# Splitting the mix of the two expert results over ScalarE, GpSimd and VectorE, with new lags and a denser schedule for the second chunk

A Trainium2 kernel in raw Bass, reviewed for correctness before it was run.

## The reference

~~~python
import numpy as np
import jax
import jax.numpy as jnp
def _softmax(x, axis=-1):
    return jax.nn.softmax(x, axis=axis)
def _gelu(x):
    return jax.nn.gelu(x, approximate=True)
def _silu(x):
    return jax.nn.silu(x)
def _sigmoid(x):
    return jax.nn.sigmoid(x)
def _layernorm(x, axis=-1, eps=1e-05):
    m = jnp.mean(x, axis=axis, keepdims=True)
    v = jnp.var(x, axis=axis, keepdims=True)
    return (x - m) / jnp.sqrt(v + eps)
def _scatter_add(tgt, idx, src, axis=0):
    return tgt.at[idx].add(src)
def _segment_sum(src, seg, n):
    return jax.ops.segment_sum(src, seg, n)
kernel_name = 'mk_seq_postln_d1_jaxref_r8_f984d6'
def setup_inputs(seed: int=0):
    np.random.seed(seed)
    _w = jnp.asarray
    def _L0_attn_setup():
        import jax, jax.numpy as jnp
        import numpy as np
        B, T, C = (2, 256, 128)
        NH = 16
        HD = C // NH
        def build_alibi_bias(n_head, max_len):
            slopes = jnp.arange(1, n_head + 1, dtype=jnp.float32) / n_head
            ar = jnp.arange(max_len, dtype=jnp.float32)
            return slopes[:, None, None] * (ar[None, None, :] - ar[None, :, None])
        key = jax.random.key(seed)
        ks = jax.random.split(key, 7)
        s = 0.02
        return {'x': jax.random.normal(ks[0], (B, T, C), dtype=jnp.float32), 'q_w': jax.random.normal(ks[1], (C, C), dtype=jnp.float32) * s, 'q_b': jnp.zeros((C,), dtype=jnp.float32), 'kv_w': jax.random.normal(ks[2], (C, 2 * C), dtype=jnp.float32) * s, 'kv_b': jnp.zeros((2 * C,), dtype=jnp.float32), 'o_w': jax.random.normal(ks[3], (C, C), dtype=jnp.float32) * s, 'o_b': jnp.zeros((C,), dtype=jnp.float32)}
    _L0_attn_in = _L0_attn_setup()
    def _L0_ffn_setup():
        import jax, jax.numpy as jnp
        import numpy as np
        TOP_K = 2
        def _ffn(x, gw, uw, dw):
            return jax.nn.silu(x @ gw.T) * (x @ uw.T) @ dw.T
        key = jax.random.key(seed)
        ks = jax.random.split(key, 8)
        w = lambda k, shape: jax.random.normal(k, shape, jnp.float32) * 0.02
        return dict(x=jax.random.normal(ks[0], (4, 256, 128), jnp.float32), gate_w=w(ks[1], (8, 128)), expert_gate=w(ks[2], (8, 352, 128)), expert_up=w(ks[3], (8, 352, 128)), expert_down=w(ks[4], (8, 128, 352)), shared_gate=w(ks[5], (352, 128)), shared_up=w(ks[6], (352, 128)), shared_down=w(ks[7], (128, 352)))
    _L0_ffn_in = _L0_ffn_setup()
    _d = {'L0_attn_x': _L0_attn_in['x'], 'L0_attn_q_w': _L0_attn_in['q_w'], 'L0_attn_q_b': _L0_attn_in['q_b'], 'L0_attn_kv_w': _L0_attn_in['kv_w'], 'L0_attn_kv_b': _L0_attn_in['kv_b'], 'L0_attn_o_w': _L0_attn_in['o_w'], 'L0_attn_o_b': _L0_attn_in['o_b'], 'L0_ffn_gate_w': _L0_ffn_in['gate_w'], 'L0_ffn_expert_gate': _L0_ffn_in['expert_gate'], 'L0_ffn_expert_up': _L0_ffn_in['expert_up'], 'L0_ffn_expert_down': _L0_ffn_in['expert_down'], 'L0_ffn_shared_gate': _L0_ffn_in['shared_gate'], 'L0_ffn_shared_up': _L0_ffn_in['shared_up'], 'L0_ffn_shared_down': _L0_ffn_in['shared_down']}
    _x0 = _d['L0_attn_x']
    _d['L0_attn_x'] = jax.random.normal(jax.random.fold_in(jax.random.key(seed), 1), (16, 512, 128), dtype=_x0.dtype)
    del _x0
    return _d
def reference(L0_attn_x, L0_attn_q_w, L0_attn_q_b, L0_attn_kv_w, L0_attn_kv_b, L0_attn_o_w, L0_attn_o_b, L0_ffn_gate_w, L0_ffn_expert_gate, L0_ffn_expert_up, L0_ffn_expert_down, L0_ffn_shared_gate, L0_ffn_shared_up, L0_ffn_shared_down):
    def _L0_attn_ref(x, q_w, q_b, kv_w, kv_b, o_w, o_b):
        import jax, jax.numpy as jnp
        import numpy as np
        B, T, C = (2, 256, 128)
        NH = 16
        HD = C // NH
        def build_alibi_bias(n_head, max_len):
            slopes = jnp.arange(1, n_head + 1, dtype=jnp.float32) / n_head
            ar = jnp.arange(max_len, dtype=jnp.float32)
            return slopes[:, None, None] * (ar[None, None, :] - ar[None, :, None])
        Bx, Tx, Cx = x.shape
        q = (x @ q_w + q_b).reshape(Bx, Tx, NH, HD).transpose(0, 2, 1, 3)
        kv = (x @ kv_w + kv_b).reshape(Bx, Tx, 2, NH, HD).transpose(2, 0, 3, 1, 4)
        k, v = (kv[0], kv[1])
        att = jnp.einsum('bhqd,bhkd->bhqk', q, k) * (1.0 / np.sqrt(HD))
        att = att + build_alibi_bias(NH, Tx)[None]
        causal = jnp.tril(jnp.ones((Tx, Tx), dtype=bool))
        att = jnp.where(causal[None, None], att, -jnp.inf)
        att = jax.nn.softmax(att, axis=-1)
        y = jnp.einsum('bhqk,bhkd->bhqd', att, v)
        y = y.transpose(0, 2, 1, 3).reshape(Bx, Tx, Cx)
        return y @ o_w + o_b
    def _L0_ffn_ref(x, gate_w, expert_gate, expert_up, expert_down, shared_gate, shared_up, shared_down):
        import jax, jax.numpy as jnp
        import numpy as np
        TOP_K = 2
        def _ffn(x, gw, uw, dw):
            return jax.nn.silu(x @ gw.T) * (x @ uw.T) @ dw.T
        B, S, H = x.shape
        xf = x.reshape(-1, H)
        T = xf.shape[0]
        E = expert_gate.shape[0]
        shared = _ffn(xf, shared_gate, shared_up, shared_down)
        logits = xf @ gate_w.T
        probs = jax.nn.softmax(logits, axis=-1)
        topw, topi = jax.lax.top_k(probs, TOP_K)
        topw = topw / (topw.sum(-1, keepdims=True) + 1e-20)
        comb = jnp.zeros((T, E), xf.dtype).at[jnp.arange(T)[:, None], topi].add(topw)
        def body(acc, ws):
            gw, uw, dw, wcol = ws
            return (acc + _ffn(xf, gw, uw, dw) * wcol[:, None], None)
        routed, _ = jax.lax.scan(body, jnp.zeros_like(xf), (expert_gate, expert_up, expert_down, comb.T))
        return (shared + routed).reshape(B, S, H)
    x = L0_attn_x
    x = _layernorm(x + _L0_attn_ref(x, L0_attn_q_w, L0_attn_q_b, L0_attn_kv_w, L0_attn_kv_b, L0_attn_o_w, L0_attn_o_b), axis=-1)
    x = _layernorm(x + _L0_ffn_ref(x, L0_ffn_gate_w, L0_ffn_expert_gate, L0_ffn_expert_up, L0_ffn_expert_down, L0_ffn_shared_gate, L0_ffn_shared_up, L0_ffn_shared_down), axis=-1)
    return x
_drawn_inputs = setup_inputs
def setup_inputs(seed=0):
    import zlib
    import numpy as np
    out = dict(_drawn_inputs(seed))
    spreads = {'L0_attn_q_b': (0.0, 0.8), 'L0_attn_kv_b': (0.0, 0.351), 'L0_attn_o_b': (0.0, 0.1)}
    factors = {'L0_attn_q_w': 8.0,
     'L0_ffn_gate_w': 8.0,
     'L0_ffn_expert_gate': 8.0,
     'L0_ffn_expert_up': 8.0,
     'L0_ffn_expert_down': 8.0,
     'L0_ffn_shared_gate': 5.908,
     'L0_ffn_shared_up': 5.853,
     'L0_ffn_shared_down': 5.877}
    for name, (base, spread) in spreads.items():
        noise = np.random.default_rng([zlib.crc32(name.encode()), seed]).standard_normal(out[name].shape)
        drawn = base * np.exp(spread * noise) if base else spread * noise
        out[name] = jnp.asarray(drawn.astype(out[name].dtype))
    for name, factor in factors.items():
        out[name] = (out[name] * factor).astype(out[name].dtype)
    return out
~~~

## The kernel before

This version passed the check below.

Parts that the change does not touch are left out, as marked.

~~~python
from contextlib import ExitStack
import concourse.bass as bass
import numpy as np
from concourse import mybir
F32 = mybir.dt.float32
BF16 = mybir.dt.bfloat16
F32R = mybir.dt.float32r
I32 = mybir.dt.int32
U16 = mybir.dt.uint16
ALU = mybir.AluOpType
ACT = mybir.ActivationFunctionType
AX = mybir.AxisListType
P = 128
B, T, C = 16, 512, 128
NH, HD = 16, 8
QT = T // P
NTILE = B * QT
QUAD = 4
NQUAD = NH // QUAD
UNITS = 10
SB, MB = 3, 3
SEQ_UNITS = NQUAD * UNITS
MAXB = 40
PARTS = 3
ROW_TILES, ROWS, SLOTS = 2, 64, 8
HALF_SLOTS, HALF_HEADS, HALF_BANKS = SLOTS // 2, NH // 2, 20
Q_PARTS = (0, 1, 2, 0, 1, 0)
K_PARTS = (0, 0, 0, 1, 1, 2)
ORDERS = ROWS // HD
LOADS = 2 * len(Q_PARTS) + 1
PROD = len(Q_PARTS)
EXTRA = (ORDERS - PROD) * HD
BIAS_ROWS = 4
MAX_AT_ROW = 0
BIAS_ROW = PARTS
CUT_ROW = BIAS_ROW + BIAS_ROWS
CUT = 64
STACKS = 3
STACK_ROWS_IN = 16 * (2 * (ORDERS - PROD) - 1)
VW = 32
SCALE = 1.0 / float(np.sqrt(HD))
NEG = -1.0e38
EPS = 1e-5
# ... lines 44 to 109 left out
KEY_TILES = (0, 1, 3, 2)
NEEDS = (QUAD, 2 * QUAD, 2 * QUAD, UNITS)
# ... lines 112 to 120 left out
DIAGONAL = (None, slice(0, 4, 3), slice(1, 4, 2))
MAX_AT = (30, 0, 10, 20)
PLACES = {
# ... lines 124 to 132 left out
FIRST_PLACES = {
# ... lines 134 to 144 left out
ROUTE_AT = 9
SCATTER_AT = (10, 13)
READERS = {
# ... lines 148 to 153 left out
STAGE = {"xt": 2, "q": 2, "k": 2, "qs": 2, "ks": 2, "qr": 2, "kr": 2, "v": 1, "ma": 1, "mra": 1, "mb": 0, "mrb": 0, "yn": -1, "o": -1, "ln0": -1, "ln1": -1, "ln2": -1, "ln3": -1, "x1t": -1, "lg": -1,
# ... lines 155 to 172 left out
NE = 8
F = 352
FCH = [(j, min(P, F - j)) for j in range(0, F, P)]
NCH = len(FCH)
TURN = 4
CHUNKS = 2
CT = NTILE // CHUNKS
GROUPS = CHUNKS * NE
CSLOT = 2 * CT + NE - 1
ZEROED = -(-CSLOT * CHUNKS // B) * B // CHUNKS
NSLOT = CHUNKS * CSLOT
RW = C + 1
# ... lines 185 to 281 left out
def attention(nc, io, dram, keep):
    with ExitStack() as ctx:
        def sb(name, shape, dt=F32):
            return ctx.enter_context(nc.sbuf_tensor(name, shape, dt))
        def ps(name, cols=T):
            return ctx.enter_context(nc.psum_tensor(name, [P, cols], F32))
        def sem(name):
            return ctx.enter_context(nc.semaphore(name))
# ... lines 290 to 339 left out
        S = {n: sem(n) for n in names}
        x_loaded = [S["x_loaded0"], S["x_loaded1"]]
        CONSTS, CONSTS_READY = 16 * 5, 7
# ... lines 343 to 351 left out
        with nc.Block() as block:
# ... lines 353 to 726 left out
            def _(dve):
# ... lines 728 to 735 left out
                def job(st, name):
# ... lines 737 to 746 left out
                    elif name in ("ma", "mb"):
                        half = "ab".index(name[1])
                        dve.wait_ge(S["m_high"], st.at(1 - half, 4, 2 * half + 1))
                        dve.scalar_tensor_tensor(mrest[:], misc[0:HALF_HEADS * QT, 0:P], -1.0, mparts[:, 0, :],
                                                 ALU.mult, ALU.subtract).then_inc(S["m_rest"], 1)
                    elif name in ("mra", "mrb"):
                        half = "ab".index(name[2])
# ... lines 754 to 757 left out
                    elif name[0] == "y" and name[1] != "n":
# ... lines 759 to 767 left out
                        dve.tensor_tensor(ynorm[:, i], view[:, :, 0:HD], rsum[:].unsqueeze(2).to_broadcast([P, NH, HD]),
                                          ALU.mult).then_inc(S["y_normed"], 1)
                    elif name == "o":
                        dve.wait_ge(S["o_ps"], st.at(-1, 1, 1))
# ... lines 772 to 774 left out
                        dve.tensor_tensor(x1_tiles[:].rearrange("p i c -> p (i c)"), misc[:],
                                          xres[:].rearrange("p i c -> p (i c)"), ALU.add).then_inc(S["z_ready"], 1)
                        dve.wait_ge(S["z_ready"], st.at(-1, 1, 1))
                        for i in range(QT):
# ... lines 779 to 825 left out
                    for g in range(NQUAD):
                        for item in plan("DVE", g, st.number):
                            if item.startswith("max") and st.has(max_stage(int(item[3:]))):
                                take_max(st, int(item[3:]))
                                at[0] += 1
                                route_some(st, at[0] - 1)
                            elif item in STAGE and has_job(st.number, item):
                                job(st, item)
                steps(dve, body)
def routing_constants():
    before = bf16_bits(np.triu(np.ones((P, P), np.float32), 1))
    rank = np.arange(NE, 0, -1, dtype=np.float32)
    slot_row = np.repeat(np.arange(NSLOT, dtype=np.float32) % CSLOT * P, NE - 1).reshape(NSLOT, NE - 1)
    token = np.arange(NTILE, dtype=np.float32)[None, :] % CT * P + np.arange(P, dtype=np.float32)[:, None]
    ids = np.stack([2 * token + 1, 2 * token + 2], axis=1)
    return before, rank, slot_row, ids
SHARED, ROUTED = "shared", "routed"
LOAD, TURNED, HIDDEN, DOWN = 5, 2, -2, -3
NORM_LAG = 7
MTURN = 8
HELD = 6
PARTED = NCH * CT // QT
KINDS = [SHARED] * PARTED + [ROUTED] * NSLOT + [SHARED] * PARTED
WHICH = [*range(PARTED), *range(NSLOT), *range(PARTED, 2 * PARTED)]
STEPS = range(-LOAD, len(KINDS) - DOWN + NORM_LAG + 14)
MIX = ((PARTED + CSLOT + 24, 3, 2), (PARTED + NSLOT + 6, 3, 4))
SPLIT_AT = 8
YTURN = 27
CHOOSE_AT = 17
WRITES_FROM = 21
LAST = {"yn": 0, "o": 2, "ln": 4, "lg": 6, "prefix": 10}
WRITES_A_STEP, NORM_TAKES, TOKENS_A_STEP = 1.55, 0.7, 0.92
def tile_at(at):
    return (KINDS[at], WHICH[at]) if 0 <= at < len(KINDS) else (None, None)
def part_at(at, parts):
    kind, n = tile_at(at)
    if kind != SHARED:
        return None, None
    group, part = divmod(n, NCH)
    return (group, part) if part in parts else (None, None)
def turns_at(step):
    return [(chunk, t) for chunk, (first, steps, turns) in enumerate(MIX)
            for t in range(-2, CT + NORM_LAG) if first + t * steps // turns == step]
def mixed_at(turn, lag):
    chunk, t = turn
    return chunk * CT + t - lag if 0 <= t - lag < CT else None
def quad_at(turn, lag):
    tile = mixed_at(turn, lag)
    return tile // QT if tile is not None and tile % QT == QT - 1 else None
def writes_by_step():
    room, tokens, results, plan = 0.0, 0, 0, {}
    for step in range(WRITES_FROM, len(KINDS) - DOWN):
        made = min(max(step + DOWN - PARTED + 1, 0), NSLOT)
        room = min(room + WRITES_A_STEP, 2.5) - NORM_TAKES * sum(quad_at(turn, 1) is not None for turn in turns_at(step))
        due = 2 * CT if step < PARTED else int(tokens_first + TOKENS_A_STEP * (step - PARTED + 1))
        now = [tokens, results]
        while room >= 1 and tokens < min(due, 2 * CT):
            tokens, room = tokens + 1, room - 1
        while room >= 1 and results < made:
            results, room = results + 1, room - 1
        if step == PARTED - 1:
            tokens_first = tokens
        plan[step] = (range(now[0], tokens), range(now[1], results))
        assert made - results < YTURN
    assert (tokens, results) == (2 * CT, NSLOT)
    return plan
def experts(nc, io, dram, keep):
    with ExitStack() as ctx:
        def sb(name, shape, dt=F32):
            return ctx.enter_context(nc.sbuf_tensor("e_" + name, shape, dt))
        def ps(name):
            return ctx.enter_context(nc.psum_tensor("e_" + name, [P, T], F32))
        def sem(name):
            return ctx.enter_context(nc.semaphore("e_" + name))
# ... lines 900 to 936 left out
        last_sum = sb("last_sum", [P, NH])
        last_y = sb("last_y", [P, QT, NH, HD])
        last_T = sb("last_T", [P, T])
        last_x = sb("last_x", [P, QT, C])
        last_stats = sb("last_stats", [P, QT, 6])
        last_mean = sb("last_mean", [P, QT, 2])
        last_var = sb("last_var", [P, QT])
        last_rstd = sb("last_rstd", [P, QT])
        half_eps = sb("half_eps", [P, 3, QT])
        gate_ps = [ps(f"gate_ps{n}") for n in range(2)]
        up_ps = [ps(f"up_ps{n}") for n in range(2)]
        x_ps = [ps(f"x_ps{n}") for n in range(2)]
        h_ps, y_ps = ps("h_ps"), ps("y_ps")
        group_ps = [h_ps, y_ps]
        names = """const_loaded experts_loaded const_set weight_kept weight_rest routed chosen prefix_ps prefix_kept placed places
            exponents exponents_done weighted experts_set ids_set x_scattered row_ready x_ready xT_kept xT_rest gate_ready up_ready
            silu_done hid_done h_ready hT_kept y_ready y_taken half_set mix_half mixed stats_taken aggregated stats_ready
            rstd_ready result_ready shift_ready last_loaded last_ps last_normed last_kept
            last_x_done last_rows_done last_xT_stored shared_rest group_kept group_rest group_ready group_taken""".split()
        S = {n: sem(n) for n in names}
        group_loaded = [sem(f"group_loaded{n}") for n in range(2)]
        xs_loaded = [sem(f"xs_loaded{n}") for n in range(TURN)]
        y_stored = [sem(f"y_stored{n}") for n in range(YTURN)]
        picked_in = [sem(f"picked_in{n}") for n in range(TURN)]
        out_stored = [sem(f"out_stored{n}") for n in range(TURN)]
        CONSTS, EXPERTS_IN = 16, 16 * 4
        def split_at(step):
            return divmod(step - SPLIT_AT, 2) if 0 <= step - SPLIT_AT < 2 * NE else None
        with nc.Block() as block:
            @block.vector
            def _(dve):
                for n in range(3):
                    dve.memset(hid[n][:, F:], 0.0).then_inc(S["const_set"], 1)
                def keep_rest(e, w):
                    dve.wait_ge(S["weight_kept"], 2 * ((e + 1) % (NE + 1)) + w + 1)
                    dve.tensor_tensor(w_in[:, e, w, 1, :], shared_in[:, w, :], w_in[:, e, w, 0, :].bitcast(F32),
                                      ALU.subtract).then_inc(S["shared_rest"], 1)
                def last_norm(i):
                    view = x_ps[i % 2][:].rearrange("p (h c) -> p h c", c=VW)
# ... lines 976 to 980 left out
                    dve.tensor_tensor(last_y[:, i], view[:, :, 0:HD], last_sum[:].unsqueeze(2).to_broadcast([P, NH, HD]),
                                      ALU.mult).then_inc(S["last_normed"], 1)
                def last_chain(step):
                    if step == LAST["o"]:
                        dve.wait_ge(S["last_ps"], QT + 2)
                        dve.wait_ge(S["last_rows_done"], 1)
                        dve.tensor_tensor(last_x[:].rearrange("p i c -> p (i c)"), x_ps[1][:],
                                          last_in[:].rearrange("p i c -> p (i c)"), ALU.add).then_inc(S["last_x_done"], 1)
                        dve.wait_ge(S["last_x_done"], 1)
                        for i in range(QT):
                            dve.bn_stats(last_stats[:, i, :], last_x[:, i, :]).then_inc(S["last_x_done"], 1)
                        dve.wait_ge(S["last_x_done"], 1 + QT)
                        for i in range(QT):
                            dve.bn_aggr(last_mean[:, i, :], last_stats[:, i, :]).then_inc(S["last_x_done"], 1)
                    elif step == LAST["ln"]:
                        dve.wait_ge(S["last_rows_done"], 3)
                        for i in range(QT):
                            dve.tensor_scalar(last_x[:, i, :], last_x[:, i, :], last_mean[:, i, 0:1], last_rstd[:, i:i + 1],
                                              ALU.subtract, ALU.mult).then_inc(S["last_x_done"], 1)
                    elif step == LAST["lg"]:
                        dve.wait_ge(S["last_ps"], QT + 4)
                        dve.tensor_copy(logits[:, last, :], x_ps[1][:, 0:QT * NE].rearrange("p (i e) -> p i e", e=NE)) \
                            .then_inc(S["last_x_done"], 1)
                        dve.wait_ge(S["last_x_done"], 2 + 3 * QT)
                for i in range(QT):
                    last_norm(i)
# ... lines 1007 to 1011 left out
                def weigh():
                    dve.wait_ge(S["exponents_done"], 2)
                    dve.tensor_reduce(norm[:], expo[:], AX.X, ALU.add).then_inc(S["weighted"], 1)
                    yield
                    dve.wait_ge(S["weighted"], 1)
                    dve.reciprocal(prob[0][:], norm[:]).then_inc(S["weighted"], 1)
                    yield
                    dve.wait_ge(S["weighted"], 2)
                    dve.tensor_tensor(prob[1][:], ratio[:], prob[0][:], ALU.mult).then_inc(S["weighted"], 1)
                    yield
                    dve.wait_ge(S["weighted"], 3)
                    dve.tensor_tensor(norm[:], prob[0][:], prob[1][:], ALU.add).then_inc(S["weighted"], 1)
                    yield
                    dve.wait_ge(S["weighted"], 4)
                    dve.tensor_scalar(norm[:], norm[:], 1e-20, None, ALU.add).then_inc(S["weighted"], 1)
                    yield
                    dve.wait_ge(S["weighted"], 5)
                    dve.reciprocal(norm[:], norm[:]).then_inc(S["weighted"], 1)
                    yield
                    dve.wait_ge(S["weighted"], 6)
                    for n in range(2):
                        dve.tensor_tensor(weight[n][:], prob[n][:], norm[:], ALU.mult).then_inc(S["weighted"], 1)
                    yield
                def choose_experts():
# ... lines 1036 to 1042 left out
                    dve.wait_ge(S["experts_set"], 2)
                    dve.tensor_reduce(expert_f[:], past[:], AX.X, ALU.add).then_inc(S["experts_set"], 1)
                    yield
                    dve.wait_ge(S["experts_set"], 3)
# ... lines 1047 to 1049 left out
                for step in STEPS:
                    last_chain(step)
                    kind, n = tile_at(step)
                    if kind:
# ... lines 1054 to 1058 left out
                        elif kind_before == SHARED:
                            dve.wait_ge(S["group_ready"], n_before + 1)
                        rows, cols = (slice(0, FCH[n % NCH][1]), T) if kind == SHARED else (slice(0, P), F)
                        dve.tensor_tensor(hid[step % len(hid)][rows, 0:cols], gate[step % 2][rows, 0:cols],
                                          up_ps[step % 2][rows, 0:cols], ALU.mult).then_inc(S["hid_done"], 1)
                    kind, n = tile_at(step + TURNED)
                    if kind == ROUTED:
# ... lines 1066 to 1069 left out
                        dve.tensor_scalar(row_i[:, n:n + 1], xs[:, n % TURN, C:RW], -1.0, None,
                                          ALU.add).then_inc(S["row_ready"], 1)
                    group, part = part_at(step + DOWN, (NCH - 1,))
                    if group is not None:
                        dve.wait_ge(S["group_ready"], NCH * (group + 1))
                        tiles = slice(group * QT, (group + 1) * QT)
                        dve.tensor_tensor(x1[:, tiles, 0:C], group_ps[group % 2][:].rearrange("p (i c) -> p i c", c=C),
                                          x1[:, tiles, 0:C], ALU.add).then_inc(S["group_taken"], 1)
                    if LAST["lg"] <= step < LAST["prefix"]:
                        for _ in range(3):
                            if next(route) == "top":
                                dve.wait_ge(S["routed"], 7)
                                dve.tensor_tensor(ratio[:], top[1][:], top[0][:], ALU.subtract).then_inc(S["exponents"], 1)
                    elif step == LAST["prefix"] + 1:
                        dve.wait_ge(S["prefix_ps"], 2)
                        dve.tensor_copy(prefix[:], x_ps[0][:]).then_inc(S["prefix_kept"], 1)
                        dve.wait_ge(S["prefix_kept"], 1)
                        next(route)
                    elif LAST["prefix"] + 1 < step < CHOOSE_AT:
                        for _ in range(3):
                            next(route, None)
                    elif CHOOSE_AT <= step < CHOOSE_AT + 5:
                        next(choosing, None)
                    elif step == PARTED + 4:
                        dve.tensor_tensor(expo[:], logits[:], top[0][:].unsqueeze(2).to_broadcast(by_expert),
                                          ALU.subtract).then_inc(S["exponents"], 1)
                    elif PARTED + 10 <= step < PARTED + 20:
                        next(weighing, None)
                    def add_choice(n, tile):
                        slot = tile % MTURN
                        dve.scalar_tensor_tensor(mixed[:, slot, :], picked[:, tile % TURN, n, :], weight[n][:, tile:tile + 1],
                                                 mixed[:, slot, :] if n else x1[:, tile, 0:C],
                                                 ALU.mult, ALU.add).then_inc(S["mixed" if n else "mix_half"], 1)
                    for turn in turns_at(step):
                        tile, tile_before = mixed_at(turn, 0), mixed_at(turn, 1)
                        if tile is not None:
                            if tile == 0:
                                dve.wait_ge(S["weighted"], 8)
                            dve.wait_ge(picked_in[tile % TURN], 16 * (tile // TURN + 1))
                            dve.wait_ge(S["group_taken"], tile // QT + 1)
                            if tile >= MTURN:
                                dve.wait_ge(S["result_ready"], tile - MTURN + 1)
                            add_choice(0, tile)
                        if tile_before is not None:
                            slot = tile_before % MTURN
                            dve.wait_ge(S["stats_taken"], tile_before + 1)
                            if tile_before >= MTURN and tile_before % QT == 0:
                                dve.wait_ge(S["shift_ready"], tile_before // QT - 1)
                            dve.bn_aggr(mean_var[:, slot, :], stats[:, slot, :]).then_inc(S["aggregated"], 1)
                        if tile is not None:
                            dve.wait_ge(S["mix_half"], tile + 1)
                            add_choice(1, tile)
                        if tile is not None:
                            dve.wait_ge(S["mixed"], tile + 1)
                            dve.bn_stats(stats[:, tile % MTURN, :], mixed[:, tile % MTURN, :]).then_inc(S["stats_taken"], 1)
            @block.sync
            def _(sp):
                for step in STEPS:
                    kind, n = tile_at(step + LOAD)
                    if kind == ROUTED:
                        slot = n % TURN
                        if n == CSLOT:
                            sp.wait_ge(S["x_scattered"], 32 * CT)
                        if n >= TURN:
                            sp.wait_ge(S["x_ready"], n + 1 - TURN)
                            sp.wait_ge(S["row_ready"], n + 1 - TURN)
                        chunk, first = divmod(n, CSLOT)
                        sp.dma_start(xs[:, slot, :], dram["x_sorted"][chunk][first * P:(first + 1) * P, :]).then_inc(xs_loaded[slot], 16)
                    group, part = part_at(step + LOAD, (0,))
                    if group is not None:
                        if group >= 2:
                            sp.wait_ge(S["group_rest"], group - 1)
                        if group == B - 1:
                            sp.wait_ge(S["last_xT_stored"], 16)
                        sp.dma_start(group_in[group % 2][:], dram["x1T"][group]).then_inc(group_loaded[group % 2], 16)
                    if step == STEPS[0]:
                        sp.dma_start(last_in[:], io["x"][B - 1].rearrange("(i p) c -> p i c", p=P)).then_inc(S["last_loaded"], 16)
                    if step == LAST["lg"] - 1:
                        sp.wait_ge(S["last_kept"], 2)
                        sp.dma_start(dram["x1T"][B - 1], last_T[:]).then_inc(S["last_xT_stored"], 16)
                    if step == 0:
                        sp.dma_start(slot_row[:], io["slot_row"].unsqueeze(0)).then_inc(S["const_loaded"], 16)
                    for turn in turns_at(step):
                        tile = mixed_at(turn, -2)
                        if tile is not None:
                            chunk, t = divmod(tile, CT)
                            if t == 0:
                                for slot in range(YTURN):
                                    sp.wait_ge(y_stored[slot], 16 * -(-((chunk + 1) * CSLOT - slot) // YTURN))
                            if tile >= TURN:
                                sp.wait_ge(S["mixed"], tile + 1 - TURN)
                            sp.dma_start(picked[:, tile % TURN, :, :], dram["y_tokens"][chunk][t * 2 * P:(t + 1) * 2 * P, :]
                                         .rearrange("(p n) c -> p n c", n=2)).then_inc(picked_in[tile % TURN], 16)
                        tile = mixed_at(turn, NORM_LAG)
                        if tile is not None:
                            sp.wait_ge(S["result_ready"], tile + 1)
                            sp.dma_start(dram["out"][tile * P:(tile + 1) * P, :], result[:, tile % TURN, :]).then_inc(out_stored[tile % TURN], 16)
                for slot in range(TURN):
                    sp.wait_ge(out_stored[slot], 16 * NTILE // TURN)
            @block.tensor
            def _(pe):
# ... lines 1171 to 1178 left out
                def last_chain(step):
# ... lines 1180 to 1188 left out
                    elif step == LAST["ln"]:
                        pe.wait_ge(S["last_x_done"], 1 + 3 * QT)
                        last_job(x_ps[0], [last_x[:, i, :] for i in range(QT)], "last_ps")
                    elif step == LAST["lg"] - 1:
# ... lines 1193 to 1207 left out
                for step in STEPS:
# ... lines 1209 to 1212 left out
                    if kind == SHARED:
                        group, part = divmod(n, NCH)
                        if step == 0:
                            pe.wait_ge(S["shared_rest"], 2)
                        pe.wait_ge(S["group_rest"], group + 1)
                        f0, fw = FCH[part]
                        for w, (bank, ready) in enumerate(banks):
# ... lines 1220 to 1242 left out
                    if kind == ROUTED:
# ... lines 1244 to 1247 left out
                        pe.wait_ge(xs_loaded[n % TURN], 16 * (n // TURN + 1))
                        pe.transpose(x_ps[n % 2][:, 0:P], xs[:, n % TURN, 0:C], ident[:]).then_inc(S["x_ready"], 1)
                    at = step + HIDDEN
                    kind, n = tile_at(at)
                    if kind:
                        pe.wait_ge(S["hid_done"], at + 1)
                    if kind == SHARED:
                        group, part = divmod(n, NCH)
                        if n == PARTED:
                            pe.wait_ge(S["hT_kept"], NSLOT)
                        elif n == PARTED + NCH:
                            pe.wait_ge(S["y_taken"], NSLOT)
                        if part == 0 and group >= 2:
                            pe.wait_ge(S["group_taken"], group - 1)
                        f0, fw = FCH[part]
                        for i in range(QT):
                            done = pe.matmul(group_ps[group % 2][:, i * P:(i + 1) * P], hid[at % len(hid)][0:fw, i * P:(i + 1) * P],
                                             shared_down[0:fw, part, :], start=part == 0 and i == 0, stop=part == NCH - 1,
                                             skip_group_check=True)
                        done.then_inc(S["group_ready"], 1)
                    elif kind == ROUTED:
                        if n == 0:
                            pe.wait_ge(S["group_taken"], CT // QT - 1)
                        else:
                            pe.wait_ge(S["hT_kept"], n)
# ... lines 1273 to 1277 left out
                    if kind == ROUTED:
                        e = expert(at)
                        if n == 0:
                            pe.wait_ge(S["group_taken"], CT // QT)
                        else:
                            pe.wait_ge(S["y_taken"], n)
# ... lines 1284 to 1291 left out
            def _(act):
# ... lines 1293 to 1297 left out
                for step in STEPS:
# ... lines 1299 to 1327 left out
                    if group is not None:
                        act.wait_ge(group_loaded[group % 2], 16 * (group // 2 + 1))
                        act.activation(group_x[group % 2][:, 0, :], group_in[group % 2][:], ACT.Copy).then_inc(S["group_kept"], 1)
                    kind, n = tile_at(step + HIDDEN)
                    if kind == ROUTED:
                        act.wait_ge(S["h_ready"], n + 1)
                        act.activation(hT[n % 2][:], h_ps[:, 0:NCH * P], ACT.Copy).then_inc(S["hT_kept"], 1)
                    if split_at(step):
                        act.wait_ge(S["experts_loaded"], EXPERTS_IN)
                        keep_high(*split_at(step))
                    kind, n = tile_at(step + DOWN)
                    if kind == ROUTED:
                        slot = n % YTURN
                        act.wait_ge(S["y_ready"], n + 1)
                        if n >= YTURN:
                            act.wait_ge(y_stored[slot], 16 * (n // YTURN))
                        act.activation(ys[:, slot, :], y_ps[:, 0:C], ACT.Copy).then_inc(S["y_taken"], 1)
                    for turn in turns_at(step):
                        tile = mixed_at(turn, NORM_LAG - 1)
                        if tile is not None:
                            act.wait_ge(S["shift_ready"], tile // QT + 1)
                            if tile >= TURN:
                                act.wait_ge(out_stored[tile % TURN], 16 * (tile // TURN))
                            slot = tile % MTURN
                            act.activation(result[:, tile % TURN, :], mixed[:, slot, :], ACT.Identity, bias=shifted[:, slot:slot + 1],
                                           scale=rstd[:, slot:slot + 1]).then_inc(S["result_ready"], 1)
            @block.gpsimd
            def _(pool):
                pool.memset(half_eps[:, 0, :], EPS).then_inc(S["half_set"], 1)
                pool.memset(half_eps[:, 1, :], -0.5).then_inc(S["half_set"], 1)
                pool.memset(half_eps[:, 2, :], 0.0).then_inc(S["half_set"], 1)
                pool.wait_ge(S["half_set"], 3)
                def keep_rest(e, w):
                    pool.wait_ge(S["weight_kept"], 2 * (e + 1) + w + 1)
                    pool.tensor_tensor(w_in[:, e, w, 1, :], raw[:, e, w, :], w_in[:, e, w, 0, :].bitcast(F32),
                                       ALU.subtract).then_inc(S["weight_rest"], 1)
                def last_chain(step):
                    if step == LAST["yn"]:
                        pool.wait_ge(S["last_loaded"], 16)
                        pool.tensor_tensor(last_in[:], last_in[:], keep["ob"][:].unsqueeze(1).to_broadcast([P, QT, C]),
                                           ALU.add).then_inc(S["last_rows_done"], 1)
                    elif step == LAST["o"]:
                        pool.wait_ge(S["last_x_done"], 1 + 2 * QT)
                        pool.tensor_tensor(last_var[:].unsqueeze(2), last_mean[:, :, 1:2], half_eps[:, 0, :].unsqueeze(2),
                                           ALU.add).then_inc(S["last_rows_done"], 1)
                        pool.wait_ge(S["last_rows_done"], 2)
                        pool.tensor_tensor(last_rstd[:], last_var[:], half_eps[:, 1, :],
                                           ALU.pow).then_inc(S["last_rows_done"], 1)
                    elif step == LAST["ln"]:
                        pool.wait_ge(S["last_x_done"], 1 + 3 * QT)
                        pool.tensor_copy(x1[:, last, 0:C], last_x[:]).then_inc(S["last_rows_done"], 1)
                        pool.wait_ge(S["last_rows_done"], 4)
                writes = writes_by_step()
                def scatter_tokens(n):
                    choice, t = divmod(n, CT)
                    if t == 0:
                        if choice == 0:
                            pool.wait_ge(S["places"], 1)
                        else:
                            pool.wait_ge(S["x_scattered"], 16 * CT)
                        pool.tensor_copy(x1[:, CT:NTILE, C:RW], keep["ids"][:, choice, CT:NTILE].unsqueeze(2)).then_inc(S["ids_set"], 1)
                        pool.wait_ge(S["ids_set"], choice + 1)
                    scatter(pool, keep, dram, 1, t, choice, S["x_scattered"])
# ... lines 1391 to 1395 left out
                                            out_offset=bass.IndirectOffsetOnAxis(ap=row_i[:, n:n + 1], axis=0),
                                            in_=ys[:, slot, :], in_offset=None, bounds_check=2 * CT * P - 1,
                                            oob_is_err=False).then_inc(y_stored[slot], 16)
                for step in STEPS:
                    last_chain(step)
                    if split_at(step):
                        keep_rest(*split_at(step))
                    group, part = part_at(step + TURNED, (0,))
                    if group is not None:
                        pool.wait_ge(S["group_kept"], group + 1)
                        pool.tensor_tensor(group_x[group % 2][:, 1, :], group_in[group % 2][:],
                                           group_x[group % 2][:, 0, :].bitcast(F32), ALU.subtract).then_inc(S["group_rest"], 1)
                    tokens, results = writes.get(step, ((), ()))
                    for n in tokens:
                        scatter_tokens(n)
                    for n in results:
                        scatter_result(n)
                    for turn in turns_at(step):
                        quad = quad_at(turn, 1)
                        if quad is not None:
                            four = slice(quad % 2 * QT, quad % 2 * QT + QT)
                            pool.wait_ge(S["aggregated"], QT * (quad + 1))
                            pool.tensor_tensor(var_eps[:, four].unsqueeze(2), mean_var[:, four, 1:2], half_eps[:, 0, :].unsqueeze(2),
                                               ALU.add).then_inc(S["stats_ready"], 1)
                            pool.tensor_tensor(minus_mean[:, four].unsqueeze(2), half_eps[:, 2, :].unsqueeze(2), mean_var[:, four, 0:1],
                                               ALU.subtract).then_inc(S["stats_ready"], 1)
                            pool.wait_ge(S["stats_ready"], 2 * quad + 2)
                            if quad >= 2:
                                pool.wait_ge(S["result_ready"], QT * (quad - 1))
                            pool.tensor_tensor(rstd[:, four], var_eps[:, four], half_eps[:, 1, :],
                                               ALU.pow).then_inc(S["rstd_ready"], 1)
                            pool.wait_ge(S["rstd_ready"], quad + 1)
                            pool.tensor_tensor(shifted[:, four], minus_mean[:, four], rstd[:, four],
                                               ALU.mult).then_inc(S["shift_ready"], 1)
_INPUTS = {"x": "L0_attn_x", "q_w": "L0_attn_q_w", "q_b": "L0_attn_q_b", "kv_w": "L0_attn_kv_w", "kv_b": "L0_attn_kv_b",
           "o_w": "L0_attn_o_w", "o_b": "L0_attn_o_b", "gate_w": "L0_ffn_gate_w", "expert_gate": "L0_ffn_expert_gate",
           "expert_up": "L0_ffn_expert_up", "expert_down": "L0_ffn_expert_down", "shared_gate": "L0_ffn_shared_gate",
# ... lines 1433 to 1450 left out
def build(nc, io):
    dram = {"out": io["out"],
            "x_sorted": [nc.dram_tensor(f"x_sorted{c}", (ZEROED * P, RW), F32).ap() for c in range(CHUNKS)],
            "x1T": nc.dram_tensor("x1T_all", (B, P, T), F32).ap(),
            "y_tokens": [nc.dram_tensor(f"y_tokens{c}", (2 * CT * P, C), F32).ap() for c in range(CHUNKS)]}
    with ExitStack() as ctx:
        def sb(name, shape, dt=F32):
            return ctx.enter_context(nc.sbuf_tensor(name, shape, dt))
# ... lines 1459 to 1473 left out
def kernel(**inputs):
# ... lines 1475 to 1478 left out
    io = {n: nc.dram_tensor("in_" + n, a.shape, mybir.dt.from_np(a.dtype), kind="ExternalInput").ap()
          for n, a in arrays.items()}
    io["out"] = nc.dram_tensor("out", (B * T, C), F32, kind="ExternalOutput").ap()
# ... lines 1482 to 1485 left out
~~~

## The change

The mix of each token tile took two fused multiply-adds on VectorE. The second result is now scaled in place by ScalarE, GpSimd adds the residual to it, and VectorE is left with one `scalar_tensor_tensor` per tile, one turn later. The statistics and the norm move back by one turn (`NORM_LAG = 8`), and the write planner charges GpSimd for its new work. With VectorE relieved, the second chunk's mix runs at three tiles per two steps instead of four per three, to shorten the tail.

~~~diff
--- before.py
+++ after.py
@@ -840,22 +840,22 @@
     ids = np.stack([2 * token + 1, 2 * token + 2], axis=1)
     return before, rank, slot_row, ids
 SHARED, ROUTED = "shared", "routed"
 LOAD, TURNED, HIDDEN, DOWN = 5, 2, -2, -3
-NORM_LAG = 7
+NORM_LAG = 8
 MTURN = 8
 HELD = 6
 PARTED = NCH * CT // QT
 KINDS = [SHARED] * PARTED + [ROUTED] * NSLOT + [SHARED] * PARTED
 WHICH = [*range(PARTED), *range(NSLOT), *range(PARTED, 2 * PARTED)]
 STEPS = range(-LOAD, len(KINDS) - DOWN + NORM_LAG + 14)
-MIX = ((PARTED + CSLOT + 24, 3, 2), (PARTED + NSLOT + 6, 3, 4))
+MIX = ((PARTED + CSLOT + 24, 3, 2), (PARTED + NSLOT + 6, 2, 3))
 SPLIT_AT = 8
 YTURN = 27
 CHOOSE_AT = 17
 WRITES_FROM = 21
 LAST = {"yn": 0, "o": 2, "ln": 4, "lg": 6, "prefix": 10}
-WRITES_A_STEP, NORM_TAKES, TOKENS_A_STEP = 1.55, 0.7, 0.92
+WRITES_A_STEP, NORM_TAKES, HALF_TAKES, TOKENS_A_STEP = 1.55, 0.7, 0.3, 0.92
 def tile_at(at):
     return (KINDS[at], WHICH[at]) if 0 <= at < len(KINDS) else (None, None)
 def part_at(at, parts):
     kind, n = tile_at(at)
@@ -875,9 +875,10 @@
 def writes_by_step():
     room, tokens, results, plan = 0.0, 0, 0, {}
     for step in range(WRITES_FROM, len(KINDS) - DOWN):
         made = min(max(step + DOWN - PARTED + 1, 0), NSLOT)
-        room = min(room + WRITES_A_STEP, 2.5) - NORM_TAKES * sum(quad_at(turn, 1) is not None for turn in turns_at(step))
+        room = min(room + WRITES_A_STEP, 2.5) - NORM_TAKES * sum(quad_at(turn, 2) is not None for turn in turns_at(step))
+        room -= HALF_TAKES * sum(mixed_at(turn, 0) is not None for turn in turns_at(step))
         due = 2 * CT if step < PARTED else int(tokens_first + TOKENS_A_STEP * (step - PARTED + 1))
         now = [tokens, results]
         while room >= 1 and tokens < min(due, 2 * CT):
             tokens, room = tokens + 1, room - 1
@@ -951,9 +952,9 @@
         names = """const_loaded experts_loaded const_set weight_kept weight_rest routed chosen prefix_ps prefix_kept placed places
             exponents exponents_done weighted experts_set ids_set x_scattered row_ready x_ready xT_kept xT_rest gate_ready up_ready
             silu_done hid_done h_ready hT_kept y_ready y_taken half_set mix_half mixed stats_taken aggregated stats_ready
             rstd_ready result_ready shift_ready last_loaded last_ps last_normed last_kept
-            last_x_done last_rows_done last_xT_stored shared_rest group_kept group_rest group_ready group_taken""".split()
+            last_x_done last_rows_done second_scaled last_xT_stored shared_rest group_kept group_rest group_ready group_taken""".split()
         S = {n: sem(n) for n in names}
         group_loaded = [sem(f"group_loaded{n}") for n in range(2)]
         xs_loaded = [sem(f"xs_loaded{n}") for n in range(TURN)]
         y_stored = [sem(f"y_stored{n}") for n in range(YTURN)]
@@ -1094,32 +1095,23 @@
                         dve.tensor_tensor(expo[:], logits[:], top[0][:].unsqueeze(2).to_broadcast(by_expert),
                                           ALU.subtract).then_inc(S["exponents"], 1)
                     elif PARTED + 10 <= step < PARTED + 20:
                         next(weighing, None)
-                    def add_choice(n, tile):
-                        slot = tile % MTURN
-                        dve.scalar_tensor_tensor(mixed[:, slot, :], picked[:, tile % TURN, n, :], weight[n][:, tile:tile + 1],
-                                                 mixed[:, slot, :] if n else x1[:, tile, 0:C],
-                                                 ALU.mult, ALU.add).then_inc(S["mixed" if n else "mix_half"], 1)
                     for turn in turns_at(step):
-                        tile, tile_before = mixed_at(turn, 0), mixed_at(turn, 1)
+                        tile, tile_before = mixed_at(turn, 1), mixed_at(turn, 2)
                         if tile is not None:
-                            if tile == 0:
-                                dve.wait_ge(S["weighted"], 8)
                             dve.wait_ge(picked_in[tile % TURN], 16 * (tile // TURN + 1))
-                            dve.wait_ge(S["group_taken"], tile // QT + 1)
+                            dve.wait_ge(S["mix_half"], tile + 1)
                             if tile >= MTURN:
                                 dve.wait_ge(S["result_ready"], tile - MTURN + 1)
-                            add_choice(0, tile)
+                            dve.scalar_tensor_tensor(mixed[:, tile % MTURN, :], picked[:, tile % TURN, 0, :], weight[0][:, tile:tile + 1],
+                                                     picked[:, tile % TURN, 1, :], ALU.mult, ALU.add).then_inc(S["mixed"], 1)
                         if tile_before is not None:
                             slot = tile_before % MTURN
                             dve.wait_ge(S["stats_taken"], tile_before + 1)
                             if tile_before >= MTURN and tile_before % QT == 0:
                                 dve.wait_ge(S["shift_ready"], tile_before // QT - 1)
                             dve.bn_aggr(mean_var[:, slot, :], stats[:, slot, :]).then_inc(S["aggregated"], 1)
-                        if tile is not None:
-                            dve.wait_ge(S["mix_half"], tile + 1)
-                            add_choice(1, tile)
                         if tile is not None:
                             dve.wait_ge(S["mixed"], tile + 1)
                             dve.bn_stats(stats[:, tile % MTURN, :], mixed[:, tile % MTURN, :]).then_inc(S["stats_taken"], 1)
             @block.sync
@@ -1342,8 +1334,15 @@
                         if n >= YTURN:
                             act.wait_ge(y_stored[slot], 16 * (n // YTURN))
                         act.activation(ys[:, slot, :], y_ps[:, 0:C], ACT.Copy).then_inc(S["y_taken"], 1)
                     for turn in turns_at(step):
+                        tile = mixed_at(turn, 0)
+                        if tile is not None:
+                            if tile == 0:
+                                act.wait_ge(S["weighted"], 8)
+                            act.wait_ge(picked_in[tile % TURN], 16 * (tile // TURN + 1))
+                            act.activation(picked[:, tile % TURN, 1, :], picked[:, tile % TURN, 1, :], ACT.Identity,
+                                           scale=weight[1][:, tile:tile + 1]).then_inc(S["second_scaled"], 1)
                         tile = mixed_at(turn, NORM_LAG - 1)
                         if tile is not None:
                             act.wait_ge(S["shift_ready"], tile // QT + 1)
                             if tile >= TURN:
@@ -1410,9 +1409,15 @@
                         scatter_tokens(n)
                     for n in results:
                         scatter_result(n)
                     for turn in turns_at(step):
-                        quad = quad_at(turn, 1)
+                        tile = mixed_at(turn, 0)
+                        if tile is not None:
+                            pool.wait_ge(S["second_scaled"], tile + 1)
+                            pool.wait_ge(S["group_taken"], tile // QT + 1)
+                            pool.tensor_tensor(picked[:, tile % TURN, 1, :], picked[:, tile % TURN, 1, :], x1[:, tile, 0:C],
+                                               ALU.add).then_inc(S["mix_half"], 1)
+                        quad = quad_at(turn, 2)
                         if quad is not None:
                             four = slice(quad % 2 * QT, quad % 2 * QT + QT)
                             pool.wait_ge(S["aggregated"], QT * (quad + 1))
                             pool.tensor_tensor(var_eps[:, four].unsqueeze(2), mean_var[:, four, 1:2], half_eps[:, 0, :].unsqueeze(2),
~~~

## The check

The check is the build for the chip, then a run in the instruction-level simulator with its race detector on. The run must end, and the outputs must be finite and agree with the reference within bounds. The ways it can end:

A. it passes
B. a data race: two accesses to the same memory (SBUF, PSUM or DRAM) that nothing orders, a PSUM bank conflict among them
C. a semaphore race: a wait that different increments can meet, or an increment or clear that is not ordered with a wait and can change what the wait sees
D. deadlock or hang: instructions wait on each other for ever, whether the build finds the cycle, the simulator stops, or the run times out
E. NaN or inf turns up in an output or on the way
F. wrong values: finite, but they differ from the reference by more than the check allows
G. a read of memory that was never written or still holds another tile's data, or an access out of bounds
H. the build refuses the kernel: no space, an operand or instruction that the hardware rules do not allow, or a check of the builder such as low-precision accumulation
I. the chip stops the program with an error

## The review, before the run

**`picked` slot.** The load by SP is followed by ACT, which waits on `picked_in` and scales half 1 in place. Pool waits `second_scaled >= tile + 1` and adds `x1`. DVE waits `mix_half >= tile + 1` and reads both halves. SP refills only after `mixed >= tile + 1 - TURN`, which sits behind that whole chain. Safe.

**Weights.** ACT waits `weighted >= 8` at tile 0. `weigh()` gives six single increments and then two, so 8 is the final count. Safe.

**`mixed`, `stats`, `shifted`, `rstd`.** DVE still waits on `result_ready` before reusing a `mixed` slot. `bn_aggr` and the quad both moved to lag 2. ACT emits tile t-7 at turn t; its quad closes at GpSimd turn 4q+5, and ACT first needs it at 4q+7. Consistent.

**Chunk overlap.** Tile 31's result falls at step 119+57=176. Tile 32's falls at 172+4=176, and chunk 0 is listed first. Order holds.

**Write plan.** GpSimd now waits on ACT inside a turn, so every result that SP's `y_stored` waits need must be scattered earlier.
- At step 118 about 85 results are out, and chunk 0 needs 71.
- The backlog peaks near 23, below `YTURN`, around step 89. It clears near step 147 despite `HALF_TAKES`.
- All 142 results are out by about step 168, before chunk 1's first GpSimd turn at 172.

The asserts hold.

**Operands and numerics.** Shapes are [128, 128], and the scale is a [P, 1] pointer. GpSimd touches only SBUF. The sum is only reassociated. One more semaphore fits the budget.

**`group_taken` against the new rate: least trust.** `group_taken` is incremented only by DVE, in its own step loop, at `part_at(step + DOWN, (NCH - 1,))`. Here `PARTED` = 24, `NSLOT` = 142, and the second shared part starts at index 166. Group g ≥ 8 is therefore taken at DVE step 171 + 3(g-8), which is four tiles per three steps.

Chunk 1 turns fall at `172 + t*2//3`, three tiles per two steps. That is faster than the groups arrive. DVE handles tile 32+t at turn t+1. First tile of each group:

| t | group | DVE mix step | group taken at step |
|---|---|---|---|
| 0 | 8 | 172 | 171 |
| 4 | 9 | 175 | 174 |
| 8 | 10 | 178 | 177 |
| 12 | 11 | 180 | 180 |
| 16 | 12 | 183 | 183 |
| 20 | 13 | 186 | 186 |
| 24 | 14 | **188** | **189** |

Within one step the take precedes the turns, so equal steps are fine. At t=24 the order inverts:
- Turn 25 is at 172 + 50//3 = 188. DVE executes `dve.wait_ge(S["mix_half"], tile + 1)` with tile 56, so it needs 57.
- GpSimd gives increment 57 only after `pool.wait_ge(S["group_taken"], tile // QT + 1)`, which needs 15.
- The 15th take is group 14, part 2. That is `WHICH[186]` = 44 = (14, 2), at DVE step 186 + 3 = 189.

DVE runs in order. It waits at step 188 for GpSimd, and GpSimd waits for an instruction DVE would issue at step 189. No other engine increments either semaphore, so neither wait can end.

The old rate, `172 + t*3//4`, put t=4k at 172+3k against 171+3k, always one step behind the take. The extra lag of one turn is worth only about two thirds of a step and cannot absorb the drift over eight groups. Chunk 0 is unaffected, since its groups are taken by step 26, so the run gets deep into the tail before stopping.

No unordered access was found before that point.

Chances: A 3%, B 2%, C 1%, D 91%, E 0.5%, F 1%, G 0.5%, H 1%, I 0%.

Forecast: D

## The result

The version deadlocked.

~~~text
DeadlockException: Deadlock detected!
simulate(): machine quiescent with 22 timeline(s) still parked — deadlock:
  core 0 I-16128: parked on SemWait { wait: SyncWait { sync_type: semaphore, id: 194, ant_name: Some("e_mix_half"), wait_mode: sem_ge_imm, wait_value: Some(57), wait_reg: None }, receive_overhead_ns: 11 }
  core 0 I-16929: parked on SemWait { wait: SyncWait { sync_type: semaphore, id: 195, ant_name: Some("e_mixed"), wait_mode: sem_ge_imm, wait_value: Some(57), wait_reg: None }, receive_overhead_ns: 0 }
  core 0 I-27166: parked on DeviceAcquire { device: Engine { engine: PE, component: WAIT_STAGE }, role: OTHER, parts: DeviceParts { mask: 65535, mode: 0 } }
  core 0 I-27166: parked on SemWait { wait: SyncWait { sync_type: semaphore, id: 188, ant_name: Some("e_hid_done"), wait_mode: sem_ge_imm, wait_value: Some(190), wait_reg: None }, receive_overhead_ns: 29 }
  core 0 I-27167: parked on DeviceAcquire { device: Engine { engine: PE, component: WAIT_STAGE }, role: OTHER, parts: DeviceParts { mask: 65535, mode: 0 } }
  core 0 I-27168: parked on DeviceAcquire { device: Engine { engine: PE, component: WAIT_STAGE }, role: OTHER, parts: DeviceParts { mask: 65535, mode: 0 } }
  core 0 I-27169: parked on DeviceAcquire { device: Engine { engine: PE, component: WAIT_STAGE }, role: OTHER, parts: DeviceParts { mask: 65535, mode: 0 } }
  core 0 I-29060: parked on SemWait { wait: SyncWait { sync_type: semaphore, id: 201, ant_name: Some("e_shift_ready"), wait_mode: sem_ge_imm, wait_value: Some(14), wait_reg: None }, receive_overhead_ns: 4 }
  core 0 I-30362: parked on SemWait { wait: SyncWait { sync_type: semaphore, id: 214, ant_name: Some("e_group_taken"), wait_mode: sem_ge_imm, wait_value: Some(15), wait_reg: None }, receive_overhead_ns: 35 }
  core 0 I-30364: parked on DeviceAcquire { device: Engine { engine: Pool, component: WAIT_STAGE }, role: OTHER, parts: DeviceParts { mask: 65535, mode: 0 } }
  core 0 I-30410: parked on DeviceAcquire { device: Engine { engine: PE, component: WAIT_STAGE }, role: OTHER, parts: DeviceParts { mask: 65535, mode: 0 } }
  Core 0: PL waits for DVE, DVE waits for PL.
  Core 0: PL is stuck at I-30362 (TensorTensor, kernel.py:1417): e_group_taken (Sem214) is 14 and must be >= 15. DVE I-16139 (TensorTensor, kernel.py:1077) would add 1, but comes 6 instructions after I-16128, where DVE is stuck; 1 more instruction would add to it.
[cut]
~~~

## The repair

A later version passed the same check. Against the failing version:

~~~diff
--- before.py
+++ after.py
@@ -842,19 +842,19 @@
 SHARED, ROUTED = "shared", "routed"
 LOAD, TURNED, HIDDEN, DOWN = 5, 2, -2, -3
 NORM_LAG = 8
 MTURN = 8
 HELD = 6
 PARTED = NCH * CT // QT
 KINDS = [SHARED] * PARTED + [ROUTED] * NSLOT + [SHARED] * PARTED
 WHICH = [*range(PARTED), *range(NSLOT), *range(PARTED, 2 * PARTED)]
 STEPS = range(-LOAD, len(KINDS) - DOWN + NORM_LAG + 14)
-MIX = ((PARTED + CSLOT + 24, 3, 2), (PARTED + NSLOT + 6, 2, 3))
+MIX = ((PARTED + CSLOT + 24, 3, 2), (PARTED + NSLOT + 6, 3, 4))
 SPLIT_AT = 8
 YTURN = 27
 CHOOSE_AT = 17
 WRITES_FROM = 21
 LAST = {"yn": 0, "o": 2, "ln": 4, "lg": 6, "prefix": 10}
 WRITES_A_STEP, NORM_TAKES, HALF_TAKES, TOKENS_A_STEP = 1.55, 0.7, 0.3, 0.92
 def tile_at(at):
     return (KINDS[at], WHICH[at]) if 0 <= at < len(KINDS) else (None, None)
 def part_at(at, parts):
~~~

## Why

The second chunk's mix was scheduled faster than the groups it depends on are finished. DVE then waits for GpSimd, while GpSimd waits for an instruction that stands later in DVE's own stream.

**The two schedules.** `CT` is 32, `PARTED` is 24 and `NSLOT` is 142. The second shared part therefore begins at index 166.
- DVE increments `group_taken` at `part_at(step + DOWN, (NCH - 1,))`, with `DOWN` = -3. For group 8+k this is step 171+3k: three steps for the four tiles of a group.
- The change set the second `MIX` entry to `(PARTED + NSLOT + 6, 2, 3)`, so turn t of chunk 1 falls at step 172 + t*2//3. Four tiles then take only 8/3 steps.

GpSimd adds `x1` to tile 32+t at turn t, after `pool.wait_ge(S["group_taken"], tile // QT + 1)`. DVE mixes the same tile at turn t+1, after `dve.wait_ge(S["mix_half"], tile + 1)`.

For the first tile of group 8+k, DVE's wait falls at step 172 + (8k+2)//3, against the take at 171+3k. Before the rounding down, the margin shrinks by a third of a step per group:
- For k = 3, 4 and 5 both fall in the same step: 180, 183 and 186. That is still in order, because the take precedes the turns in the step body.
- For k = 6 the wait is at step 188 and the take at step 189.

**The cycle.** k = 6 is tile 56, group 14.
- GpSimd handles tile 56 at turn 24, step 172 + 48//3 = 188. It needs `group_taken` to be 15.
- DVE meets `mix_half >= 57` at turn 25, also step 188.
- The 15th take is at index 186, which is group 14, part 2. DVE issues it at step 189, after its own wait.

The tool reports the same numbers. DVE's I-16128 is parked on `e_mix_half` with value 57. GpSimd's I-30362 sees `e_group_taken` at 14 and needs 15. The DVE instruction that would add 1 "comes 6 instructions after I-16128".

**The other parked waits follow from it.**
- `e_mixed` at 57 is SP's refill for tile 60, turn 26.
- `e_shift_ready` at 14 is ACT's wait for quad 13, which GpSimd closes at turn 25, after its stuck add.
- `e_hid_done` at 190 is PE waiting for DVE's product of step 189.

**The repair.** Its only changed line restores `3, 4`. Turn t then falls at 172 + t*3//4. DVE's wait for the first tile of group 8+k falls at 172+3k, always one step after the take at 171+3k. For tile 56 the wait is at step 190 and the take at 189.

This removes the cycle rather than hiding it, since both streams again advance four tiles per three steps. The `writes_by_step` plan reads `turns_at`, but at either rate chunk 1 charges it only from step 172, when all 142 results are already planned, so the planned writes are the same in both versions.

The rest of the change stays in the version that passed: `NORM_LAG = 8`, the ScalarE scaling, the GpSimd add, `HALF_TAKES` and `second_scaled`. None of it is at fault alone, although the new DVE-to-GpSimd wait is what makes this a cycle of two engines. In the kernel before, DVE itself waited on `group_taken`.

**Not settled.** Starting the denser schedule one step later, at `PARTED + NSLOT + 7`, would put tile 56's wait at step 189 and tile 60's at 192, each in the step of its take. By the arithmetic that clears this cycle; it was not run. Nothing shown says whether it would pass otherwise or be faster.

## On a chip

It would hang on a chip as well, because neither semaphore can reach its value while both in-order streams are stopped. This rests on the order of the waits in the code and on the Trainium skill's page "Debugging Trainium Hangs", which names unsatisfiable semaphore waits as a usual cause of kernel hangs and describes the execution timeout that reports them; no chip run is shown.

## The review in hindsight

The review was right, and named the cycle with the values the tool later printed: `mix_half` 57 and `group_taken` 15. The deciding step was to turn both schedules into step numbers, "Group g ≥ 8 is therefore taken at DVE step 171 + 3(g-8)" against "172 + t*2//3", and to list every group rather than the first. The early groups pass. Only the row for t=24 shows 188 before 189.

It also settled the equal-step rows by position in the loop body ("Within one step the take precedes the turns, so equal steps are fine"). Without that, the stall would have been placed at t=12.

One small weakness is "One more semaphore fits the budget", given without a count. The build got past that point, so nothing turned on it.

## What to carry to other kernels

When a static schedule's rate is changed, compute the step of each wait and of the increment it needs for every trip, up to the last one. A consumer that is even slightly faster than its producer uses up a starting margin, so the first trips can look safe. Where the producer's increment sits later in the stream of an engine that waits, directly or through another engine, on the consumer, the overtaking is a deadlock rather than a delay. Within a shared step, check which of the two comes first in the loop body.
